# A change to a kernel

A Trainium2 kernel in raw Bass. Each change is traced through the code before it is run; then its result is given, and at the end why.

## The inputs

The reference program's inputs, by name, type and shape:

~~~text
L0_attn_hidden_states: float32 [2, 2048, 128]
L0_attn_rel_pos: float32 [1]
L0_attn_Wq: float32 [128, 128]
L0_attn_Wk: float32 [128, 128]
L0_attn_Wv: float32 [128, 128]
L0_attn_Wo: float32 [128, 128]
L0_ffn_Wg: float32 [128, 8]
L0_ffn_W1: float32 [8, 128, 256]
L0_ffn_W2: float32 [8, 256, 128]
~~~

## The kernel

This version passes the check below. Parts that the changes do not touch are left out, as marked.

~~~python
from contextlib import ExitStack
import concourse.bass as bass
from concourse import mybir
F32 = mybir.dt.float32
F32R = mybir.dt.float32r
U32 = mybir.dt.uint32
ALU = mybir.AluOpType
ACT = mybir.ActivationFunctionType
AX_X = mybir.AxisListType.X
P = 128
HEADS = 8
DH = P // HEADS
CHUNK = 64
PAIRS = HEADS // 2
PW = 2 * DH
TILE = 512
GROUPS = TILE // P
CHUNKS = TILE // CHUNK
TILES = 8
BATCHES = 2
PER_BATCH = TILES // BATCHES
EXPERTS = 8
TOP = 2
HIDDEN = 256
HALVES = HIDDEN // P
LN_EPS = 1e-5
TOP_EPS = 1e-8
PARTS = 4
PER_PART = EXPERTS // PARTS
DMA = 16
AHEAD = 1
X_RING = 6
XT_RING = 3
# ... lines 34 to 39 stand in the diff
C_FIRST = C_QKV + 3 * P
C_EVEN = C_FIRST
C_ODD = C_EVEN + 1
C_IDENT = C_ODD + 1
C_DK = C_IDENT + P
C_SECOND = C_DK + P
C_DQ = C_SECOND
C_DECAY = C_DQ + CHUNK
C_THIRD = C_DECAY + HEADS * CHUNK
C_SMASK = C_THIRD
C_SDECAY = C_SMASK + PW
C_IOTA = C_SDECAY + PW * (CHUNKS + 1)
C_WO = C_IOTA + EXPERTS
C_WG = C_WO + P
# ... lines 54 to 56 left out
def buffers(s):
    return 1 if s == 1 else 0
def before(s):
    return 0 if s < 2 else 1 if s == 2 else s
def build(nc, x, x_tr, w1, w2, constants, scratch, out):
    x_t = x.rearrange("b (t g p) d -> (b t) p g d", g=GROUPS, p=P)
    row = EXPERTS * TILE
    with ExitStack() as ctx:
        def sb(name, shape, dt=F32):
            return ctx.enter_context(nc.sbuf_tensor(name, shape, dt))
        def sem(name):
            return ctx.enter_context(nc.semaphore(name))
# ... lines 69 to 72 left out
        w2_hi, w2_lo = (sb(n, [P, EXPERTS * HALVES, P], F32R) for n in ("w2_hi", "w2_lo"))
# ... lines 74 to 82 left out
        act_hi, act_lo = (sb(n, [P, 4, HALVES, TILE], F32R) for n in ("act_hi", "act_lo"))
        act_sf = sb("act_sf", [P, 2, 2, HALVES, TILE])
# ... lines 85 to 94 left out
        v_flat = two("v_z", GROUPS * PAIRS * 4 * DH, "act")
# ... lines 96 to 100 left out
        attn = [b.rearrange("p (n g j i) -> p n g j i", n=PAIRS, j=2, i=CHUNK)
                for b in two("attn", HEADS * GROUPS * CHUNK, "act")]
        update = sb("update", [P, BATCHES, PW, CHUNKS + 1])
# ... lines 104 to 128 left out
        out_sb = sb("out_sb", [P, TILE])
        zeros = sb("zeros", [P, P])
        table_load = sb("table_load", [P, 1])
        h_ps = ctx.enter_context(nc.psum_tensor("h_ps", [P, 2, HALVES, TILE], F32))
        y_ps = ctx.enter_context(nc.psum_tensor("y_ps", [P, TILE], F32))
        bank = [ctx.enter_context(nc.psum_tensor(f"bank{i}", [P, TILE], F32)) for i in range(3)]
        b0 = (bank[0][:], h_ps[:, 0, 0])
        b1 = (bank[1][:], h_ps[:, 0, 1])
        b2 = (bank[2][:], h_ps[:, 1, 0])
        late_bank = bank[1][:]
        center_bank = (y_ps[:], h_ps[:, 1, 1])
        def v_bank(s):
            return b1[buffers(s)] if s < 2 else b2[0]
        def score_bank(s, pair):
# ... lines 143 to 152 stand in the diff
            return y_ps[:] if s == 0 else b0[0]
        def sum_bank(f):
            return b2[0] if f == TILES - 2 else y_ps[:]
        ident = cst[:, C_IDENT:C_IDENT + P]
        wo = cst[:, C_WO:C_WO + P]
        wg_in = cst[:, C_WG:C_WG + EXPERTS]
        first_loaded, second_loaded, third_loaded = sem("first_loaded"), sem("second_loaded"), sem("third_loaded")
        center_loaded, w_center_done, w_center_ready = sem("center_loaded"), sem("w_center_done"), sem("w_center_ready")
        w1_loaded, w2_loaded = sem("w1_loaded"), sem("w2_loaded")
        piece_done, piece_whole, piece_low = sem("piece_done"), sem("piece_whole"), sem("piece_low")
        w2_high, w2_low = sem("w2_high"), sem("w2_low")
        zeroed, exponents_set, spare_zeroed = sem("zeroed"), sem("exponents_set"), sem("spare_zeroed")
        x_loaded = [sem(f"x_loaded{i}") for i in range(X_RING)]
        x_t_loaded = [sem(f"x_t_loaded{i}") for i in range(XT_RING)]
# ... lines 167 to 171 left out
        q_m_ready, q_d_ready, k_t_ready = sem("q_m_ready"), sem("q_d_ready"), sem("k_t_ready")
        k_d_ready, v_z_ready = sem("k_d_ready"), sem("v_z_ready")
        qk_done, attn_ready = sem("qk_done"), sem("attn_ready")
        u_done, update_ready, state_ready = sem("u_done"), sem("update_ready"), sem("state_ready")
        av_done, o_t_ready, wo_done, x2_ready = sem("av_done"), sem("o_t_ready"), sem("wo_done"), sem("x2_ready")
        t2_done, x_hi_ready, x_lo_ready = sem("t2_done"), sem("x_hi_ready"), sem("x_lo_ready")
        x2_t_ready = sem("x2_t_ready")
        router_done, logit_sum_ready, top_ready, shifted_ready, logits_ready, expd_ready = (
            sem("router_done"), sem("logit_sum_ready"), sem("top_ready"), sem("shifted_ready"), sem("logits_ready"),
# ... lines 181 to 183 left out
        combine_ready, root_t_done, root_t_ready, root_stored = (
            sem("combine_ready"), sem("root_t_done"), sem("root_t_ready"), sem("root_stored"))
        scale_loaded = [[sem(f"scale_loaded{i}{j}") for j in range(PARTS)] for i in range(2)]
        h_done, act_s_ready, act_hi_ready, act_f_ready = (
            sem("h_done"), sem("act_s_ready"), sem("act_hi_ready"), sem("act_f_ready"))
# ... lines 189 to 193 left out
        PIECES = 1 + EXPERTS // 2
# ... lines 195 to 201 left out
        def pool_lows(u):
            return HALVES * (u + 1) - dve_lows(u)
        block = ctx.enter_context(nc.Block())
        @block.sync
        def _(sp):
            def load(s):
                if s >= X_RING:
                    sp.wait_ge(t2_done, s - X_RING + 1)
                    sp.wait_ge(norm_step[1], NORM_STEPS * (s - X_RING) + 1)
                sp.dma_start(x_all[:, s % X_RING], x_t[place(s)]).then_inc(x_loaded[s % X_RING], DMA)
            def load_transposed(s):
                if s >= XT_RING:
                    sp.wait_ge(v_done, s - XT_RING + 1)
                sp.dma_start(x_t_in[:, s % XT_RING], x_tr[place(s)]).then_inc(x_t_loaded[s % XT_RING], DMA)
            def scales(s):
                sp.wait_ge(root_t_ready, s + 1)
                if s >= 2:
                    for j in range(PARTS):
                        sp.wait_ge(scale_loaded[s % 2][j], DMA * (s // 2))
                sp.dma_start(scratch[s % 2].rearrange("(r p) -> r p", p=P), combine_t[:]).then_inc(root_stored, DMA)
                sp.wait_ge(root_stored, DMA * (s + 1))
                if s == 1:
                    sp.wait_ge(piece_low, PIECES)
                    sp.wait_ge(w2_low, 4)
# ... lines 226 to 232 stand in the diff
                                 scratch[s % 2, part].partition_broadcast(P)).then_inc(scale_loaded[s % 2][j], DMA)
            def store(s):
                sp.wait_ge(out_ready, s + 1)
                sp.dma_start(out[place(s)], out_sb[:]).then_inc(out_stored, DMA)
            sp.dma_start(cst[:, C_CENTER:C_FIRST], constants[:, C_CENTER:C_FIRST]).then_inc(center_loaded, DMA)
            load_transposed(0)
            sp.dma_start(cst[:, C_FIRST:C_SECOND], constants[:, C_FIRST:C_SECOND]).then_inc(first_loaded, DMA)
            load(0)
            sp.dma_start(cst[:, C_SECOND:C_THIRD], constants[:, C_SECOND:C_THIRD]).then_inc(second_loaded, DMA)
# ... lines 242 to 247 stand in the diff
            for s in range(2, AHEAD + 3):
                load(s)
            load_transposed(3)
            scales(0)
            for f in range(TILES):
                if f >= 2:
                    store(f - 2)
                if f + 4 < TILES:
                    load(f + 4)
                    load_transposed(f + 4)
                if f + 1 < TILES:
                    scales(f + 1)
            store(TILES - 2)
            store(TILES - 1)
            sp.wait_ge(out_stored, DMA * TILES)
        @block.tensor
        def _(pe):
            def keep_warm(n):
                for _ in range(n):
                    pe.matmul(y_ps[:, 0:P], zeros[:], zeros[:], start=True, stop=True)
            def w1_product(f, e):
                u = EXPERTS * f + e
                if f == 0 and e % 2 == 0:
                    pe.wait_ge(piece_low, 2 + e // 2)
# ... lines 272 to 286 stand in the diff
                    pe.matmul(h, w1_hi[:, e, cols], x_lo[:, f % X2T_RING], start=False, stop=False)
                    last = pe.matmul(h, w1_hi[:, e, cols], x_hi[:, f % X2T_RING], start=False, stop=True)
                last.then_inc(h_done, 1)
            def w2_product(u):
                f, e, r = u // EXPERTS, u % EXPERTS, u % 4
                if f == 0 and e % 2 == 0:
# ... lines 293 to 299 stand in the diff
                    pe.wait_ge(y_t_ready, f - 1)
                    pe.wait_ge(o_t_ready, TILES)
                y = sum_bank(f)
                pe.wait_ge(act_hi_ready, u + 1)
                for n in range(HALVES):
                    pe.matmul(y, w2_lo[:, HALVES * e + n], act_hi[:, r, n], start=(e == 0 and n == 0), stop=False)
                    pe.matmul(y, w2_hi[:, HALVES * e + n], act_hi[:, r, n], start=False, stop=False)
                pe.wait_ge(pool_low_ready, pool_lows(u))
                if dve_lows(u):
                    pe.wait_ge(dve_low_ready, dve_lows(u))
                for n in range(HALVES):
                    last = pe.matmul(y, w2_hi[:, HALVES * e + n], act_lo[:, r, n], start=False,
                                     stop=(e == EXPERTS - 1 and n == HALVES - 1))
                last.then_inc(y_done, 1)
            def center_attention():
                pe.wait_ge(center_loaded, DMA)
                pe.matmul(b1[0][:, 0:3 * P], cst[:, C_CENTER:C_CENTER + P], cst[:, C_QKV:C_QKV + 3 * P],
                          start=True, stop=True).then_inc(w_center_done, 1)
            def center_piece(i):
                if i == 0:
# ... lines 320 to 327 stand in the diff
            def project_q(s):
                b = buffers(s)
# ... lines 330 to 337 stand in the diff
                    pe.wait_ge(root_t_ready, s - 1)
                pe.matmul(b2[b], w_center[:, 0], x_t_in[:, s % XT_RING], start=True, stop=True).then_inc(q_done, 1)
            def project_k(s):
                b = buffers(s)
                if s == 1:
                    pe.wait_ge(attn_ready, 1)
                pe.matmul(b0[b], w_center[:, 1], x_t_in[:, s % XT_RING], start=True, stop=True).then_inc(k_done, 1)
            def project_v(s):
                if s == 1:
                    pe.wait_ge(attn_ready, 2)
                elif s >= 2:
                    pe.wait_ge(q_d_ready, s + 1)
                for g in range(GROUPS):
                    last = pe.matmul(v_bank(s)[:, P * g:P * (g + 1)], x_t_in[:, s % XT_RING, P * g:P * (g + 1)],
                                     w_center[:, 2], start=True, stop=True)
                last.then_inc(v_done, 1)
            def transpose_k(s):
                b = buffers(s)
                if s == 0:
                    pe.wait_ge(first_loaded, DMA)
                pe.wait_ge(k_t_ready, s + 1)
# ... lines 359 to 395 stand in the diff
                            rows = slice(CHUNK * c, CHUNK * (c + 1))
                            cols = slice(PW * pair, PW * (pair + 1))
                            last = pe.matmul(chunk_bank(s, c)[cols, PW * g:PW * (g + 1)], k_d[b][rows, g, cols],
                                             v_z[b][rows, PAIRS * g + pair, ::3], start=(g == 0),
                                             stop=(g == GROUPS - 1), skip_group_check=True)
                last.then_inc(u_done, 1)
            def outputs_within(s):
                b = buffers(s)
                pe.wait_ge(attn_ready, PAIRS * (s + 1))
                pe.wait_ge(update_ready, 2 * (s + 1))
                for g in range(GROUPS):
                    for j in range(2):
                        for pair in range(PAIRS):
                            for c in range(2):
                                rows = slice(CHUNK * c, CHUNK * (c + 1))
                                pe.matmul(chunk_bank(s, c)[PW * pair:PW * (pair + 1), CHUNK * g:CHUNK * (g + 1)],
                                          v_z[b][rows, PAIRS * g + pair, 2 * j:2 * j + 2], attn[b][rows, pair, g, j],
                                          start=(g == 0 and j == 0), stop=False, skip_group_check=True)
            def outputs_before(s):
                b = buffers(s)
                pe.wait_ge(state_ready, s + 1)
                for g in range(GROUPS):
                    for c in range(2):
                        for pair in range(PAIRS):
                            rows = slice(PW * pair, PW * (pair + 1))
                            last = pe.matmul(chunk_bank(s, c)[rows, CHUNK * g:CHUNK * (g + 1)],
                                             state[rows, s % 2, :, 2 * g + c], chunk_of(q_d[b][rows], 2 * g + c),
                                             start=False, stop=(g == GROUPS - 1), skip_group_check=True)
                last.then_inc(av_done, 1)
            def project_out(s):
                if s == 0:
                    pe.wait_ge(third_loaded, DMA)
                elif s == 1:
                    pe.wait_ge(x2_t_ready, 1)
                pe.wait_ge(o_t_ready, s + 1)
                for g in range(GROUPS):
                    last = pe.matmul(late_bank[:, P * g:P * (g + 1)], o_t[buffers(s)][:, g], wo, start=True, stop=True)
                last.then_inc(wo_done, 1)
            def transpose_x2(s):
                pe.wait_ge(x2_ready, s + 1)
                for g in range(GROUPS):
                    last = pe.transpose(late_bank[:, P * g:P * (g + 1)], x_all[:, s % X_RING, g], ident)
                last.then_inc(t2_done, 1)
            def route(s):
                r = s % X2T_RING
                pe.wait_ge(x_hi_ready, s + 1)
                pe.wait_ge(x_lo_ready, s + 1)
                if s == 0:
                    pe.wait_ge(o_t_ready, 1)
                    pe.wait_ge(piece_low, 1)
                else:
                    pe.wait_ge(x2_t_ready, s + 1)
                parts = wg_parts[:].rearrange("p n e -> p (n e)")
                for g in range(GROUPS):
                    o = router_bank(s)[:, 2 * EXPERTS * g:2 * EXPERTS * (g + 1)]
                    pe.matmul(o, x_lo[:, r, P * g:P * (g + 1)], parts, start=True, stop=False)
                    last = pe.matmul(o, x_hi[:, r, P * g:P * (g + 1)], parts, start=False, stop=True)
                last.then_inc(router_done, 1)
# ... lines 454 to 460 stand in the diff
                    pe.wait_ge(root_t_ready, s)
                pe.transpose(root_bank(s)[0:EXPERTS * GROUPS, 0:P], combine_r[:].rearrange("p e g -> p (e g)"),
                             ident).then_inc(root_t_done, 1)
            def slot(f, n):
                a, p = f + AHEAD + 1, f + AHEAD
                if p < TILES:
                    if n == 0 and f >= 1:
                        project_out(p)
                    if n == 2:
# ... lines 470 to 476 stand in the diff
                        project_q(a)
                        project_k(a)
                    if n == 3:
# ... lines 480 to 489 stand in the diff
                        outputs_within(a)
                    if n == 14:
                        outputs_before(a)
            pe.wait_ge(zeroed, 1)
            keep_warm(7)
            center_attention()
            project_q(0)
# ... lines 497 to 526 stand in the diff
                        w1_product(f, e)
                    slot(f, 2 * e)
                    if EXPERTS * f + e >= LAG:
                        w2_product(EXPERTS * f + e - LAG)
                    slot(f, 2 * e + 1)
            for u in range(UNITS - LAG, UNITS):
                w2_product(u)
        @block.vector
        def _(dve):
            def statistics(s, which):
                r, xs = s % STAT_RING, x_all[:, s % X_RING]
                if which == 0:
                    dve.wait_ge(x_loaded[s % X_RING], DMA * (s // X_RING + 1))
                for g in range(GROUPS):
                    last = nc.vector.bn_stats(stats[:, which, r, g], xs[:, g])
                last.then_inc(norm_step[which], 1)
                dve.wait_ge(norm_step[which], NORM_STEPS * s + 1)
                for g in range(GROUPS):
                    last = nc.vector.bn_aggr(moments[:, which, r, g], stats[:, which, r, g])
                last.then_inc(norm_step[which], 1)
# ... lines 547 to 551 left out
                if which == 0:
                    dve.wait_ge(variance_ready[0], s + 1)
                    if s >= STAT_RING:
                        dve.wait_ge(v_z_ready, s - STAT_RING + 1)
                    nc.vector.reciprocal(precision[:, r], variance[:, 0, r]).then_inc(precision_ready, 1)
            def decay_q(s):
                b = buffers(s)
                dve.wait_ge(q_m_ready, s + 1)
                if before(s):
                    dve.wait_ge(av_done, before(s))
                nc.vector.tensor_tensor(
                    q_d[b].rearrange("p (c i) -> p c i", i=CHUNK), b2[b].rearrange("p (c i) -> p c i", i=CHUNK),
                    cst[:, C_DQ:C_DQ + CHUNK].unsqueeze(1).to_broadcast([P, CHUNKS, CHUNK]), ALU.mult
                ).then_inc(q_d_ready, 1)
            def decay_k(s):
                b = buffers(s)
                dve.wait_ge(kt_done, s + 1)
                if before(s):
                    dve.wait_ge(u_done, before(s))
                nc.vector.tensor_tensor(
                    k_d[b], b0[b].rearrange("p (g d) -> p g d", d=P),
                    cst[:, C_DK:C_DK + P].unsqueeze(1).to_broadcast([P, GROUPS, P]), ALU.mult
# ... lines 574 to 580 stand in the diff
                    table = cst[:, C_DECAY + P * pair:C_DECAY + P * (pair + 1)]
                    nc.vector.tensor_tensor(
                        attn[b][:, pair].rearrange("p g j i -> p g (j i)"),
                        score_bank(s, pair).rearrange("p (g n) -> p g n", n=P),
                        table.unsqueeze(1).to_broadcast([P, GROUPS, P]), ALU.mult).then_inc(attn_ready, 1)
            def mask_updates(s):
                r = s % 2
                dve.wait_ge(u_done, s + 1)
                if s >= 2:
                    dve.wait_ge(state_ready, s - 1)
                    nc.vector.tensor_copy(update[:, r, :, 0], state[:, r, :, CHUNKS])
                mask = cst[:, C_SMASK:C_SMASK + PW].unsqueeze(1).to_broadcast([P, GROUPS, PW])
                for c in range(2):
                    nc.vector.tensor_tensor(update[:, r, :, 1 + c::2].rearrange("p e g -> p g e"),
                                            chunk_bank(s, c)[:, 0:GROUPS * PW].rearrange("p (g e) -> p g e", e=PW), mask,
                                            ALU.mult).then_inc(update_ready, 1)
            def scan_states(s):
                r = s % 2
                dve.wait_ge(update_ready, 2 * (s + 1))
                if s >= 2:
                    dve.wait_ge(av_done, s - 1)
# ... lines 602 to 605 left out
            def add_attention(s):
                r, xs = s % STAT_RING, x_all[:, s % X_RING]
                dve.wait_ge(wo_done, s + 1)
                dve.wait_ge(rstd_ready[0], s + 1)
                for g in range(GROUPS):
                    last = nc.vector.scalar_tensor_tensor(
                        out=xs[:, g], in0=late_bank[:, P * g:P * (g + 1)], scalar=rstd[:, 0, r, g:g + 1],
                        in1=xs[:, g], op0=ALU.mult, op1=ALU.add)
                last.then_inc(x2_ready, 1)
                dve.wait_ge(x2_ready, s + 1)
# ... lines 616 to 620 left out
            def shift_logits(s):
                dve.wait_ge(router_done, s + 1)
                l_ps = router_bank(s)[:, 0:2 * GROUPS * EXPERTS].rearrange("p (g n e) -> p g e n", n=2, e=EXPERTS)
                nc.vector.tensor_reduce(logit_sum[:], l_ps, AX_X, ALU.add).then_inc(logit_sum_ready, 1)
                dve.wait_ge(logit_sum_ready, s + 1)
# ... lines 626 to 634 left out
            def choose(s):
# ... lines 636 to 638 left out
                for g in range(GROUPS):
                    last = nc.vector.max(best[:, g], expd[:, g])
                last.then_inc(choose_step, 1)
                nc.vector.tensor_reduce(total[:], expd[:], AX_X, ALU.add).then_inc(choose_step, 1)
                chosen_step(1)
                for g in range(GROUPS):
                    last = nc.vector.max_index(best_at[:, g], best[:, g], expd[:, g])
                last.then_inc(choose_step, 1)
# ... lines 647 to 679 left out
            def scale_h(f, e):
                u = EXPERTS * f + e
                if e % PER_PART == 0:
                    dve.wait_ge(scale_loaded[f % 2][e // PER_PART], DMA * (f // 2 + 1))
                dve.wait_ge(h_done, u + 1)
                if u == 0:
                    dve.wait_ge(av_done, 2)
# ... lines 687 to 690 left out
                nc.vector.scalar_tensor_tensor(
                    out=act_s[:, u % 2], in0=h_ps[:, u % 2], scalar=0.0,
                    in1=scale[:, f % 2, e].unsqueeze(1).to_broadcast([P, HALVES, TILE]),
                    op0=ALU.max, op1=ALU.mult).then_inc(act_s_ready, 1)
# ... lines 695 to 707 left out
                if f >= 1:
                    dve.wait_ge(out_stored, DMA * f)
                nc.vector.tensor_tensor(out_sb[:], y_t[:] if f < TILES - 1 else sum_bank(f), x2_t[:, f % X2T_RING],
                                        ALU.add).then_inc(out_ready, 1)
            nc.vector.memset(zeros[:], 0.0).then_inc(zeroed, 1)
            nc.vector.memset(v_flat[0], 0.0).then_inc(zeroed, 1)
            nc.vector.memset(update[:], 0.0).then_inc(zeroed, 1)
            dve.wait_ge(zeroed, 3)
            statistics(0, 0)
            dve.wait_ge(second_loaded, DMA)
            decay_q(0)
            dve.wait_ge(first_loaded, DMA)
            decay_k(0)
            decay_scores(0, (0, 1, 2, 3))
# ... lines 722 to 748 stand in the diff
                if a < TILES:
                    decay_q(a)
                if p < TILES:
                    low_x(p)
                    statistics(p, 1)
                scale_h(f, 2)
                low(u + 1)
                if a < TILES:
                    decay_k(a)
                if p < TILES <= a:
                    shift_logits(p)
                scale_h(f, 3)
# ... lines 761 to 779 stand in the diff
                scale_h(f, 6)
                low(u + 5)
                if a + 1 < TILES:
                    statistics(a + 1, 0)
                scale_h(f, 7)
                low(u + 6)
                if f >= 1:
                    add_experts(f - 1)
            low(UNITS - 1)
            add_experts(TILES - 1)
        @block.scalar
        def _(act):
            def copy_centered():
                act.wait_ge(w_center_done, 1)
                nc.scalar.copy(w_center[:].rearrange("p n d -> p (n d)"), b1[0][:, 0:3 * P]).then_inc(w_center_ready, 1)
            def high_piece(i):
                act.wait_ge(piece_done, i + 1)
                hi, whole = ((wg_parts[:, 0], wg_in) if i == 0 else
                             (w[:, 2 * i - 2:2 * i].rearrange("p e h -> p (e h)") for w in (w1_hi, w1_in)))
                nc.scalar.copy(hi, center_bank[i % 2][:, 0:hi.shape[1]])
                nc.scalar.copy(whole, center_bank[i % 2][:, 0:hi.shape[1]]).then_inc(piece_whole, 1)
            def high_second():
                act.wait_ge(w2_loaded, DMA)
                nc.scalar.copy(w2_hi[:], w2_in).then_inc(w2_high, 1)
            def mask_q(s):
# ... lines 805 to 811 stand in the diff
                act.wait_ge(k_done, s + 1)
                nc.scalar.copy(k_t[buffers(s)], b0[buffers(s)]).then_inc(k_t_ready, 1)
            def copy_v(s):
                b = buffers(s)
                act.wait_ge(v_done, s + 1)
                act.wait_ge(precision_ready, s + 1)
                if s == 1:
                    act.wait_ge(spare_zeroed, 1)
                if before(s):
                    act.wait_ge(av_done, before(s))
                for g in range(GROUPS):
                    last = nc.scalar.activation(v_z[b][:, PAIRS * g:PAIRS * (g + 1), ::3],
                                                v_bank(s)[:, P * g:P * (g + 1)].rearrange("p (n h d) -> p n h d", h=2, d=DH),
                                                ACT.Copy, scale=precision[:, s % STAT_RING, g:g + 1])
                last.then_inc(v_z_ready, 1)
            def copy_o(s):
                b = buffers(s)
                act.wait_ge(av_done, s + 1)
                if before(s):
                    act.wait_ge(wo_done, before(s))
                for c in range(2):
                    last = nc.scalar.copy(o_t[b][:, :, c],
                                          chunk_bank(s, c)[:, 0:TILE // 2].rearrange("p (g i) -> p g i", i=CHUNK))
                last.then_inc(o_t_ready, 1)
            def high_x(s):
                act.wait_ge(t2_done, s + 1)
                if s >= X2T_RING:
                    act.wait_ge(h_done, EXPERTS * (s - X2T_RING + 1))
                nc.scalar.copy(x_hi[:, s % X2T_RING], late_bank).then_inc(x_hi_ready, 1)
# ... lines 841 to 850 left out
            def copy_roots(s):
                act.wait_ge(root_t_done, s + 1)
                if s >= 1:
                    act.wait_ge(root_stored, DMA * s)
                nc.scalar.copy(combine_t[:], root_bank(s)[0:EXPERTS * GROUPS, 0:P]).then_inc(root_t_ready, 1)
            def square_high(u):
                act.wait_ge(act_s_ready, u + 1)
# ... lines 858 to 871 left out
                if f >= 1:
                    act.wait_ge(out_ready, f)
                nc.scalar.copy(y_t[:], sum_bank(f)).then_inc(y_t_ready, 1)
            act.wait_ge(zeroed, 1)
            nc.scalar.activation(table_load[:], zeros[:, 0:1], ACT.Exp)
            act.wait_ge(zeroed, 3)
            copy_centered()
            act.wait_ge(first_loaded, DMA)
            mask_q(0)
            copy_k(0)
            copy_v(0)
            mask_q(1)
            copy_k(1)
# ... lines 885 to 900 stand in the diff
                    mask_q(a)
                if f == 0:
                    high_x(p)
                    copy_k(a)
                square(u)
                if f >= 1 and a < TILES:
                    copy_k(a)
                if f >= 1 and p < TILES:
                    high_x(p)
                square(u + 1)
                if p < TILES:
                    keep_x(p)
                if a < TILES:
# ... lines 914 to 925 left out
                if p < TILES:
                    copy_roots(p)
                square(u + 6)
                if a < TILES:
                    copy_o(a)
                square(u + 7)
        @block.gpsimd
        def _(pool):
            def root_variance(s, which):
                r = s % STAT_RING
                pool.wait_ge(variance_ready[which], s + 1)
                if s >= STAT_RING:
                    pool.wait_ge((x2_ready, logits_ready)[which], s - STAT_RING + 1)
                nc.gpsimd.tensor_tensor(rstd[:, which, r], variance[:, which, r], minus_half[:], ALU.pow
                                        ).then_inc(rstd_ready[which], 1)
# ... lines 941 to 946 left out
            def low_piece(i):
                pool.wait_ge(piece_whole, i + 1)
# ... lines 949 to 951 left out
            def low_second():
                pool.wait_ge(w2_high, 1)
                for i in range(4):
                    part = slice(4 * i, 4 * (i + 1))
                    nc.gpsimd.tensor_tensor(w2_lo[:, part], w2_in[:, part], w2_hi[:, part].bitcast(F32), ALU.subtract
                                            ).then_inc(w2_low, 1)
            def low(u):
                pool.wait_ge(act_f_ready, u + 1)
                if u >= 4:
                    pool.wait_ge(y_done, u - 3)
                for n in range(HALVES if u < SHARED_FROM * EXPERTS else 1):
                    nc.gpsimd.tensor_tensor(act_lo[:, u % 4, n], act_f[:, u % 2, n], act_hi[:, u % 4, n].bitcast(F32),
                                            ALU.subtract).then_inc(pool_low_ready, 1)
            nc.gpsimd.memset(minus_half[:], -0.5).then_inc(exponents_set, 1)
            nc.gpsimd.memset(half[:], 0.5).then_inc(exponents_set, 1)
            nc.gpsimd.memset(v_flat[1], 0.0).then_inc(spare_zeroed, 1)
            pool.wait_ge(exponents_set, 2)
# ... lines 969 to 982 stand in the diff
                if f >= 1:
                    low(u - 1)
                low(u)
                low(u + 1)
                if p < TILES:
                    root_variance(p, 1)
                low(u + 2)
                if p < TILES <= a:
                    root_shares(p)
                low(u + 3)
                if a < TILES:
                    root_shares(p)
                low(u + 4)
                low(u + 5)
                if a + 1 < TILES:
                    root_variance(a + 1, 0)
# ... lines 999 to 1039 left out
~~~

## The check

Each version is built for the chip and then run in the instruction-level simulator with its race detector on. The run must end, and the outputs must be finite and agree with the reference within bounds. A version can fail by a data race, a semaphore race, a deadlock, NaN or inf, wrong values, a read of memory that it has not written, or a refusal by the build. The simulator fills memory that was never written with NaN and refuses most reads of bytes that still belong to an earlier tile. The race detector takes semaphore waits and drains, with what follows from them, as order. Queue order serves between TensorE's matmuls and transposes, except in the row-tile case below; on another engine it does not order a compute instruction's write after an earlier compute instruction's read, whatever the distance. It also counts as data races, when nothing orders them, two engines on one PSUM bank and 32-partition quadrant, reads included; two matmuls from different row tiles of one tiling mode into one bank and quadrant; and two Pool instructions in which different Q7 cores both read or both write the same 16 partitions, the cores being counted from each operand's start partition. A wait on an engine's compute instruction covers its earlier compute instructions. Most reads of SBUF or PSUM bytes last written under another tensor's name are refused, padding included.

## Change 1, to the kernel above

~~~diff
--- before.py
+++ after.py
@@ -34,6 +34,7 @@
 X2T_RING = 3
 STAT_RING = 4
 LAG = 3
+LENT = 5
 SHARED_FROM = 6
 C_CENTER = 0
 C_QKV = C_CENTER + P
@@ -143,10 +144,10 @@
             if s == 0:
                 return (b0[1], b1[1], center_bank[0], center_bank[1])[pair]
             if s == 1:
-                return (b1[1], b2[1], b0[1], b0[0])[pair]
-            return (b0, b1, b2, b0)[pair][0]
+                return (center_bank[0], center_bank[1], b2[1], b0[0])[pair]
+            return (h_ps[:, LENT % 2, HALVES - 1], b1[0], b2[0], b0[0])[pair]
         def chunk_bank(s, c):
-            return (b1, b2)[c][buffers(s)]
+            return (b2[0], b0[0])[c] if s == 1 else (b1[0], b2[0])[c]
         def router_bank(s):
             return b2[0] if s == 0 else late_bank
         def root_bank(s):
@@ -226,7 +227,9 @@
                 for j in range(PARTS):
                     if s == 0 and j == PARTS // 2:
                         sp.wait_ge(u_done, 2)
-                    if s >= 2:
+                    if s >= 1 and j >= 1:
+                        sp.wait_ge(act_s_ready, EXPERTS * s + PER_PART * j - 3)
+                    elif s >= 2:
                         sp.wait_ge(act_s_ready, EXPERTS * (s - 2) + PER_PART * (j + 1))
                     part = slice(j * row // PARTS, (j + 1) * row // PARTS)
                     sp.dma_start(scale[:, s % 2].rearrange("p e n -> p (e n)")[:, part],
@@ -242,6 +245,7 @@
             load_transposed(1)
             sp.dma_start(cst[:, C_THIRD:], constants[:, C_THIRD:]).then_inc(third_loaded, DMA)
             load(1)
+            sp.wait_ge(av_done, 1)
             sp.dma_start(w1_in, w1.rearrange("e d h -> d e h")).then_inc(w1_loaded, DMA)
             sp.dma_start(w2_in, w2.rearrange("e (n h) d -> h (e n) d", h=P)).then_inc(w2_loaded, DMA)
             load_transposed(2)
@@ -272,15 +276,19 @@
                 if u == 0:
                     pe.wait_ge(x_hi_ready, 1)
                     pe.wait_ge(x_lo_ready, 1)
-                    pe.wait_ge(o_t_ready, 2)
+                    pe.wait_ge(k_d_ready, 2)
+                    pe.wait_ge(v_z_ready, 2)
                 elif u == 1:
-                    pe.wait_ge(piece_whole, PIECES)
+                    pe.wait_ge(attn_ready, PAIRS + 3)
+                    pe.wait_ge(piece_whole, 4)
                 else:
                     if e == 0:
                         pe.wait_ge(x_hi_ready, f + 1)
                         pe.wait_ge(x_lo_ready, f + 1)
                     pe.wait_ge(act_s_ready, u - 1)
                 for n in range(HALVES):
+                    if e == LENT and n == HALVES - 1 and f + AHEAD + 1 < TILES:
+                        pe.wait_ge(attn_ready, PAIRS * (f + AHEAD + 1) + 1)
                     cols = slice(n * P, (n + 1) * P)
                     h = h_ps[:, u % 2, n]
                     pe.matmul(h, w1_lo[:, e, cols], x_hi[:, f % X2T_RING], start=True, stop=False)
@@ -293,7 +301,7 @@
                     pe.wait_ge(w2_high, 1)
                     pe.wait_ge(w2_low, 1 + e // 2)
                 if u == 0:
-                    pe.wait_ge(root_t_ready, 1)
+                    pe.wait_ge(piece_whole, PIECES)
                 elif e == 0 and f < TILES - 2:
                     pe.wait_ge(y_t_ready, f)
                 elif e == 0:
@@ -320,8 +328,12 @@
                     pe.wait_ge(third_loaded, DMA)
                 elif i == 1:
                     pe.wait_ge(w1_loaded, DMA)
-                if i >= 2:
+                if i < 2:
+                    pe.wait_ge(attn_ready, PAIRS + i + 1)
+                else:
                     pe.wait_ge(piece_whole, i - 1)
+                if i == 4:
+                    pe.wait_ge(root_t_ready, 1)
                 whole = wg_in if i == 0 else w1_in[:, 2 * i - 2:2 * i].rearrange("p e h -> p (e h)")
                 pe.matmul(center_bank[i % 2][:, 0:whole.shape[1]], cst[:, C_CENTER:C_CENTER + P], whole,
                           start=True, stop=True).then_inc(piece_done, 1)
@@ -330,8 +342,8 @@
                 if s == 0:
                     pe.wait_ge(w_center_ready, 1)
                 pe.wait_ge(x_t_loaded[s % XT_RING], DMA * (s // XT_RING + 1))
-                if before(s):
-                    pe.wait_ge(o_t_ready, before(s))
+                if s >= 2:
+                    pe.wait_ge(o_t_ready, s)
                 if s == 2:
                     pe.wait_ge(logit_sum_ready, 1)
                 if s >= 3:
@@ -359,37 +371,40 @@
                 for g in range(GROUPS):
                     last = pe.transpose(b0[b][:, P * g:P * (g + 1)], k_t[b][:, P * g:P * (g + 1)], ident)
                 last.then_inc(kt_done, 1)
-            def scores(s, pairs):
-                b = buffers(s)
-                if 0 in pairs:
-                    pe.wait_ge(q_m_ready, s + 1)
-                    if s == 1:
-                        pe.wait_ge(k_d_ready, s + 1)
-                        pe.wait_ge(v_z_ready, s + 1)
-                        pe.wait_ge(q_d_ready, s + 1)
-                    elif s >= 2:
-                        pe.wait_ge(k_d_ready, s + 1)
-                        pe.wait_ge(logit_sum_ready, s)
-                else:
-                    pe.wait_ge(attn_ready, PAIRS * s + 1)
+            def scores(s):
+                b = buffers(s)
+                pe.wait_ge(q_m_ready, s + 1)
+                if s == 1:
+                    pe.wait_ge(attn_ready, PAIRS)
+                    pe.wait_ge(k_d_ready, 1)
+                    pe.wait_ge(q_d_ready, 2)
+                    pe.wait_ge(k_t_ready, 2)
+                elif s >= 2:
+                    pe.wait_ge(k_d_ready, s + 1)
+                    pe.wait_ge(v_z_ready, s + 1)
                     pe.wait_ge(q_d_ready, s + 1)
-                    pe.wait_ge(v_z_ready, s + 1)
+                    pe.wait_ge(logit_sum_ready, s)
+                    pe.wait_ge(act_s_ready, EXPERTS * (s - AHEAD - 1) + LENT - 1)
                 for g in range(GROUPS):
                     for c in range(2):
-                        for pair in pairs:
+                        for pair in range(PAIRS):
                             rows = slice(PW * pair, PW * (pair + 1))
                             last = pe.matmul(score_bank(s, pair)[CHUNK * c:CHUNK * (c + 1), P * g:P * (g + 1)],
                                              chunk_of(k_t[b][rows], 2 * g + c), chunk_of(q_m[b][rows], 2 * g + c),
                                              start=(g == 0), stop=(g == GROUPS - 1), skip_group_check=True)
-                last.then_inc(qk_done, len(pairs) // 2)
+                last.then_inc(qk_done, 1)
             def state_updates(s):
                 b = buffers(s)
+                if s <= 1:
+                    pe.wait_ge(k_d_ready, s + 1)
+                    pe.wait_ge(v_z_ready, s + 1)
                 if s == 0:
-                    pe.wait_ge(k_d_ready, 1)
-                    pe.wait_ge(v_z_ready, 1)
                     pe.wait_ge(q_d_ready, 1)
+                elif s == 1:
+                    pe.wait_ge(o_t_ready, 1)
+                    pe.wait_ge(attn_ready, PAIRS * 2)
                 else:
-                    pe.wait_ge(attn_ready, PAIRS * s + (2 if s == 1 else 3))
+                    pe.wait_ge(attn_ready, PAIRS * s + 3)
                 for g in range(GROUPS):
                     for pair in range(PAIRS):
                         for c in range(2):
@@ -454,7 +469,7 @@
             def transpose_roots(s):
                 pe.wait_ge(combine_ready, s + 1)
                 if s == 0:
-                    pe.wait_ge(piece_whole, PIECES)
+                    pe.wait_ge(piece_whole, 3)
                 elif s < TILES - 1:
                     pe.wait_ge(attn_ready, PAIRS * (s + 2))
                 else:
@@ -470,7 +485,7 @@
                         transpose_x2(p)
                     if n == (5 if a < TILES else 4):
                         route(p)
-                    if n == (12 if a < TILES else 13):
+                    if n == 13:
                         transpose_roots(p)
                 if a < TILES:
                     if n == 1:
@@ -480,10 +495,8 @@
                         transpose_k(a)
                     if n == 4:
                         project_v(a)
-                    if n == 7:
-                        scores(a, (0, 1))
-                    if n == 9:
-                        scores(a, (2, 3))
+                    if n == 2 * (LENT - 1):
+                        scores(a)
                     if n == 11:
                         state_updates(a)
                     if n == 13:
@@ -497,30 +510,30 @@
             project_k(0)
             project_v(0)
             transpose_k(0)
-            scores(0, (0, 1, 2, 3))
+            scores(0)
             project_q(1)
             state_updates(0)
             project_k(1)
+            outputs_within(0)
+            outputs_before(0)
+            scores(1)
+            project_out(0)
             project_v(1)
             transpose_k(1)
-            outputs_within(0)
-            outputs_before(0)
             center_piece(0)
             center_piece(1)
-            project_out(0)
-            scores(1, (0, 1, 2, 3))
             transpose_x2(0)
             center_piece(2)
             route(0)
+            state_updates(1)
+            w1_product(0, 0)
+            outputs_within(1)
             center_piece(3)
-            state_updates(1)
-            center_piece(4)
             transpose_roots(0)
-            outputs_within(1)
             outputs_before(1)
-            w1_product(0, 0)
             project_out(1)
             w1_product(0, 1)
+            center_piece(4)
             for f in range(TILES):
                 for e in range(EXPERTS):
                     if EXPERTS * f + e >= 2:
@@ -574,7 +587,7 @@
                 ).then_inc(k_d_ready, 1)
             def decay_scores(s, pairs):
                 b = buffers(s)
-                dve.wait_ge(qk_done, 2 * s + pairs[-1] // 2 + 1)
+                dve.wait_ge(qk_done, s + 1)
                 if before(s):
                     dve.wait_ge(av_done, before(s))
                 for pair in pairs:
@@ -722,27 +735,26 @@
             dve.wait_ge(third_loaded, DMA)
             mask_updates(0)
             scan_states(0)
+            decay_q(1)
             statistics(1, 0)
-            decay_q(1)
-            decay_k(1)
+            decay_scores(1, (0, 1))
             add_attention(0)
             statistics(0, 1)
+            decay_scores(1, (2,))
             low_x(0)
-            decay_scores(1, (0,))
+            decay_k(1)
+            decay_scores(1, (3,))
             shift_logits(0)
-            decay_scores(1, (1,))
+            mask_updates(1)
             choose(0)
-            decay_scores(1, (2, 3))
             spread_roots(0)
-            mask_updates(1)
             scan_states(1)
             statistics(2, 0)
-            add_attention(1)
             for f in range(TILES):
                 a, p, u = f + AHEAD + 1, f + AHEAD, EXPERTS * f
                 scale_h(f, 0)
                 low(u - 1)
-                if f >= 1 and p < TILES:
+                if p < TILES:
                     add_attention(p)
                 scale_h(f, 1)
                 low(u)
@@ -761,19 +773,20 @@
                 low(u + 2)
                 if a < TILES:
                     shift_logits(p)
-                    decay_scores(a, (0, 1))
                 if p < TILES <= a:
                     choose(p)
                 scale_h(f, 4)
                 low(u + 3)
                 if a < TILES:
+                    decay_scores(a, (0,))
                     choose(p)
-                    decay_scores(a, (2, 3))
+                    decay_scores(a, (1, 2))
                 if p < TILES <= a:
                     spread_roots(p)
                 scale_h(f, 5)
                 low(u + 4)
                 if a < TILES:
+                    decay_scores(a, (3,))
                     spread_roots(p)
                     mask_updates(a)
                     scan_states(a)
@@ -805,7 +818,7 @@
                 b = buffers(s)
                 act.wait_ge(q_done, s + 1)
                 if before(s):
-                    act.wait_ge(qk_done, 2 * before(s))
+                    act.wait_ge(qk_done, before(s))
                 nc.scalar.activation(q_m[b][:, 0], b2[b], ACT.Copy, scale=cst[:, C_EVEN:C_EVEN + 1])
                 nc.scalar.activation(q_m[b][:, 1], b2[b], ACT.Copy, scale=cst[:, C_ODD:C_ODD + 1]).then_inc(q_m_ready, 1)
             def copy_k(s):
@@ -885,16 +898,16 @@
             copy_o(0)
             copy_v(1)
             high_piece(0)
+            high_x(0)
             high_piece(1)
-            high_x(0)
             high_piece(2)
             keep_x(0)
             exponentiate(0)
+            high_second()
+            copy_roots(0)
             high_piece(3)
+            copy_o(1)
             high_piece(4)
-            copy_roots(0)
-            high_second()
-            copy_o(1)
             for f in range(TILES):
                 a, p, u = f + AHEAD + 1, f + AHEAD, EXPERTS * f
                 if a < TILES:
@@ -969,14 +982,14 @@
             root_variance(0, 0)
             root_variance(1, 0)
             low_piece(0)
+            root_variance(0, 1)
             low_piece(1)
-            root_variance(0, 1)
             root_shares(0)
             pool.wait_ge(combine_ready, 1)
             low_piece(2)
+            low_second()
             low_piece(3)
             low_piece(4)
-            low_second()
             root_variance(2, 0)
             for f in range(TILES):
                 a, p, u = f + AHEAD + 1, f + AHEAD, EXPERTS * f
~~~

### Trace

1. The hunks, in order.
- `LENT = 5` is new.
- `score_bank`: s=1 uses y_ps, h_ps[1,1], h_ps[1,0], bank0. s>=2 uses h_ps[1,1], bank1, bank2, bank0.
- `chunk_bank`: s=1 moves from (h_ps[0,1], h_ps[1,0]) to (bank2, bank0). `router_bank` is unchanged context.
- `scales`: a new `act_s_ready` target for j >= 1.
- SP waits `av_done` 1 before the w1 and w2 loads.
- `w1_product`: new waits at u=0, u=1 and e=LENT.
- `w2_product(0)` waits `piece_whole` PIECES.
- `center_piece` waits on `attn_ready`, and piece 4 on `root_t_ready`. `project_q(1)` is unaffected.
- `scores`/`state_updates`: waits rewritten, and `qk_done` now counts once per tile.
- `transpose_roots(0)` waits `piece_whole` 3. Slots move, and the PE prologue is reordered.
- DVE, Act and Pool prologues are reordered, and `decay_scores` is split anew.

2. `qk_done`. `scores(s)` increments it once, and `decay_scores` waits s+1. `mask_q` waits `before(s)`: for s=2 this is 1, and for s=7 it is 7, covering the older reader of the reused q_m buffer. The counts agree.

3. Steady state, f=0, a=2. `scores(2)` runs at slot 8, inside e=4, after `w1_product(0,4)`, which wrote h_ps[0]. Does pair 0 overwrite h_ps[1,1] before `scale_h(0,3)` has read it? The wait is `act_s_ready` 8*0+5-1 = 4, which is exactly that read. `w1_product(0,5)`, n=1, then waits `attn_ready` 9, the read of pair 0. Bank1 held logits of tile 1, covered by `logit_sum_ready` 2. Bank2 held q then v, covered by `q_d_ready` and `v_z_ready` 3. Bank0 is covered by `k_d_ready` 3. Last trip, f=5, a=7: targets 8*5+4 = 44 and 4*7+1 = 29, the same relation. For f=6 there is no loan, and the condition `f + AHEAD + 1 < TILES` drops the wait.

4. Does the loan deadlock? DVE does `scale_h(f,4)`, `low(u+3)`, `decay_scores(a,(0,))` before `scale_h(f,5)`. PE issues `scores(a)` before `w1_product(f,5)`. `shift_logits(p)` comes ahead of `scale_h(f,4)` and needs slot 5's `route(p)`. No cycle.

5. `state_updates(a)` for a>=2 waits `attn_ready` 4a+3, so pairs 0, 1 and 2 are read. Its banks are bank1 and bank2, pairs 1 and 2. `transpose_roots(p)` writes bank0 after `attn_ready` 4(a+1), pair 3 included. Both close.

6. `scales(1)`, j=1 waits 8+2-3 = 7. The data is needed at `scale_h(1,2)`, which would raise the count to 11, so no cycle. `scales(2)`, j=3 waits 19 and feeds `scale_h(2,6)`, whose increment is 23. The slot's old readers ended at 8. This closes.

7. Prologue, `scores(1)`. y_ps and h_ps[1,1] carried pairs 2 and 3 of tile 0, from other row tiles; `attn_ready` 4 orders them. h_ps[1,0] held q(1), covered by `q_m_ready` 2 and `q_d_ready` 2. Bank0 held the transposed k(0), covered by `k_d_ready` 1. `center_piece(0)` and `(1)` then wait `attn_ready` 5 and 6, the reads of y_ps and h_ps[1,1]. Closed.

8. Prologue, `state_updates(1)`. Its new banks come from `return (b2[0], b0[0])[c] if s == 1 else ...`, so c=0 writes bank2 and c=1 writes bank0. Who last used them? Bank0 held pair 3 of `scores(1)`; `attn_ready` PAIRS*2 = 8 covers it. Bank2 was chunk bank c=1 of tile 0, read by `copy_o(0)`, and `o_t_ready` 1 covers that. But bank2 is also `router_bank(0)`: `return b2[0] if s == 0 else late_bank`.

9. The PE prologue reads `center_piece(2)`, `route(0)`, `state_updates(1)`. `route(0)` writes bank2 columns 0:64 and increments `router_done`. The reader is DVE's `shift_logits(0)`: `dve.wait_ge(router_done, s + 1)`, then `tensor_reduce(logit_sum[:], l_ps, ...)` with `.then_inc(logit_sum_ready, 1)`. `state_updates(1)` writes `chunk_bank(1, 0)[cols, PW * g:PW * (g + 1)]`, columns 0:128 of bank2 in all four quadrants, the logit columns included.

10. Does any wait of `state_updates(1)` cover that read? They are `k_d_ready` 2, `v_z_ready` 2, `o_t_ready` 1, `attn_ready` 8. DVE order is `low_x(0)`, `decay_k(1)`, `decay_scores(1, (3,))`, `shift_logits(0)`. The second `k_d_ready` and the eighth `attn_ready` both come from instructions before `shift_logits(0)`. `v_z_ready` 2 comes from Act's `copy_v(1)`, and `o_t_ready` 1 from `copy_o(0)`; neither depends on the logits. `route(0)`'s own waits precede its writes. The only PE wait on `logit_sum_ready` 1 is in `project_q(2)`, inside the main loop and later.

11. Could the old code's order supply it? The old c=0 and c=1 banks for tile 1 were h_ps[0,1] and h_ps[1,0], away from bank2, so no such wait was needed there. The new mapping needs one. DVE's read and PE's write have only `router_done` as common ancestor, so nothing orders them. The Trainium skill's PSUM page states that TensorE writing and VectorE reading one bank and quadrant at once is a collision, and `start=(g == 0)` also overwrites data.

12. Remaining prologue. `w1_product(0,0)` writes h_ps[0,0] and h_ps[0,1], the former k(1) and v(1), covered by `k_d_ready` 2 and `v_z_ready` 2. `w1_product(0,1)` writes h_ps[1], covered by `attn_ready` 7 and `piece_whole` 4. `transpose_roots(0)` writes y_ps after `piece_whole` 3, piece 2's read. `center_piece(4)` writes y_ps after `root_t_ready` 1. Act's `copy_roots(0)` sits before `high_piece(3)`, and PE reaches `transpose_roots(0)` without waiting for piece 3. Pool's `low_second` needs `w2_high`, which Act issues before `copy_roots(0)`. `mask_updates(1)` needs `u_done` 2, reachable. No deadlock appears. The left-out aliases of `w1_in` cannot be judged here.

13. Weighing. The lent bank, the scale loads and the reordered prologue close by their waits. The unordered pair is `shift_logits(0)` reading bank2 against `state_updates(1)` writing it. It exists on every schedule, because no semaphore chain joins them, and a race detector based on waits would report it whatever the timing. Wrong logits would be a later consequence. The forecast is a data race in the prologue.

Verdict before the run: it fails with a data race (chance of passing: 4 in 100).

### Result

The version failed with a data race.

~~~text
PsumBankConflict: PSUM bank conflict (core 0): PE WRITE(bank2) and the earlier DVE READ(bank2) both use PSUM bank 7, partitions 0-31, and nothing orders them: the earlier instruction is DVE instruction #53 and engine PE is only synchronized with DVE instructions through #52.
Prior Instruction I-3013 : DVE TensorReduce wait:S[router_done]>=1 out=[dt.float32@logit_sum_set:[[32, 128], [1, 32]]] in=[dt.float32@bank2_set:[[512, 128], [16, 4], [1, 8], [8, 2]]] op=AluOpType.add axis=AxisListType.X  update:S[logit_sum_ready]++1
Current Instruction I-490 :  PE Matmult wait:S[attn_ready]>=8 out=[dt.float32@bank2_set:[[512, 32], [1, 32]]] in=[dt.float32@act_sf_set:[[4096, 64], [48, 2], [1, 16]], dt.float32@scale_set+3584:[[8192, 64], [1, 32]]] start_tensor_calc=True stop_tensor_calc=False tile_size=(64, 32) tile_position=(0, 0) 
~~~

## Trying a fix

Steps 8 to 10 found this fault. PE's Matmult with `attn_ready`>=8 is `state_updates(1)` writing bank2; DVE instruction #53 is the TensorReduce of `shift_logits(0)`, while PE is ordered only through #52. A wait for `logit_sum_ready` 1 has to precede that write.

~~~diff
--- before.py
+++ after.py
@@ -404,4 +404,5 @@
                     pe.wait_ge(o_t_ready, 1)
                     pe.wait_ge(attn_ready, PAIRS * 2)
+                    pe.wait_ge(logit_sum_ready, 1)
                 else:
                     pe.wait_ge(attn_ready, PAIRS * s + 3)
~~~

The reduce increments `logit_sum_ready` on completion, so the wait puts its whole bank2 read before the new group. No cycle arises: `route(0)` is already issued ahead of `state_updates(1)`, and `shift_logits(0)` stands before `mask_updates(1)`, which needs `u_done` 2. Count 1 is the first tile's. The later bank2 users wait on `update_ready` 4 and `o_t_ready` 2. What remains is a hidden second fault, mainly in the left-out aliases of the weight and scale buffers. Chance of passing: 84 in 100.

The patched version passed the check.

The pass confirms that the added wait removes the conflict and that no further fault shows; the version was not run on a chip. The patch cures the fault: PE's write now follows the finished reduce. It gives up the overlap of `state_updates(1)`, and of `w1_product(0, 0)` behind it in PE's queue, with that read. The same wait directly before the prologue's `state_updates(1)` call would also serve.

## Why change 1 failed

The deciding rule is the check's bank rule, which the Trainium skill's PSUM page shares: a TensorE write meeting a VectorE read in one bank and quadrant collides. Before the change, tile 1's chunk banks were `h_ps[:, 0, 1]` and `h_ps[:, 1, 0]`, and the next writer of bank2, `project_q(2)`, waited for `logit_sum_ready` 1. A chip could get error 1004 and wrong logits (not run).

The trace in hindsight. The forecast was right. Steps 8 to 10 decided it, and the message confirms step 10's DVE order.

Step 11 is false in "have only `router_done` as common ancestor": the pair-3 instruction that makes `attn_ready` 8 also precedes both accesses, by queue order on DVE and by PE's wait. The conclusion stands, since neither orders the read before the write.

The counts recomputed in steps 3, 5, 6 and 7 hold. The pass of the patched version settles the doubts on the lent bank, the scale loads and deadlock for the simulator only. Step 12 left the aliases of `w1_in` open because those lines are left out; the pass shows no fault there.

To carry over. When a change moves a tile's output to another PSUM bank, list every reader of that bank's last contents in the quadrants it writes, small side uses such as router logits included, and check that the new writer's waits reach past each reader and not just to the instruction before it.
